# A change to a kernel

A Trainium2 kernel in raw Bass. Each change is traced through the code before it is run; then its result is given, and at the end why.

## The inputs

From the reference program:

~~~python
kernel_name = 'mk_seq_postln_d1_jaxref_r8_0fd8a5'
~~~

The reference program's inputs, by name, type and shape:

~~~text
L0_attn_x: float32 [32, 256, 128]
L0_attn_Ws: float32 [16, 128]
L0_attn_bs: float32 [16]
L0_attn_Wi: float32 [16, 128]
L0_attn_bi: float32 [16]
L0_attn_Wo: float32 [128, 16]
L0_attn_bo: float32 [128]
L0_attn_Wg: float32 [128, 128]
L0_attn_bg: float32 [128]
L0_attn_ln_w: float32 [128]
L0_attn_ln_b: float32 [128]
L0_attn_A: float32 [16, 16]
L0_ffn_gate_w: float32 [8, 128]
L0_ffn_gate_b: float32 [8]
L0_ffn_w1: float32 [8, 128, 176]
L0_ffn_b1: float32 [8, 176]
L0_ffn_w3: float32 [8, 128, 176]
L0_ffn_b3: float32 [8, 176]
L0_ffn_w2: float32 [8, 176, 128]
L0_ffn_b2: float32 [8, 128]
L0_ffn_sw1: float32 [128, 176]
L0_ffn_sb1: float32 [176]
L0_ffn_sw3: float32 [128, 176]
L0_ffn_sb3: float32 [176]
L0_ffn_sw2: float32 [176, 128]
L0_ffn_sb2: float32 [128]
~~~

## The kernel

This version passes the check below. Parts that the changes do not touch are left out, as marked.

~~~python
import concourse.bass as bass
from concourse import mybir
from contextlib import ExitStack
def rnn_gate_moe_block(nc, x, Ws, bs, Wi, bi, Wo, bo, Wg, bg, ln_w, ln_b, A,
                       gate_w, gate_b, w1, b1, w3, b3, w2, b2, sw1, sb1, sw3, sb3, sw2, sb2, out):
    fp32, bf16, int32 = mybir.dt.float32, mybir.dt.bfloat16, mybir.dt.int32
    ALU, ACT, AX = mybir.AluOpType, mybir.ActivationFunctionType, mybir.AxisListType
    B, S, D = x.shape
    N = A.shape[0]
    E, _, H = w1.shape
    P = 128
    STEPS = 16
    TOK = B * STEPS
    Q = TOK // P
    TILES = S // STEPS
    REST = H - P
# ... lines 17 to 19 left out
    CHUNKS = (8, 8)
    FIRST = [sum(CHUNKS[:c]) for c in range(len(CHUNKS))]
    LAST = [FIRST[c] + CHUNKS[c] - 1 for c in range(len(CHUNKS))]
    PAGE, HALF = 2 * P, 2
    PAGES = [(2 * TOK * t + E * (PAGE - 1)) // PAGE for t in CHUNKS]
    STRIDE = [TOK * t + PAGE for t in CHUNKS]
    ROW = D + 2
    DEST, GAIN = D, D + 1
    SLOTS_OUT = 2 * TOK * TILES
    W1A, W3A, WB, W2A, W2B, WIDE = 0, P, 2 * P, 3 * P, 4 * P, 5 * P
    BIAS = WB + REST
    REST3 = 64
    ONE, LARGE = 64, 64.0
    AT = dict(load=-48, in_stats=-38, in_rstd=-36, in_scale=-30, in_norm=-27, xnT=-19, xnT_out=-17, gate=-14, gate_out=-11, u=-5,
              ho=16, og=19, ogT=21, x1=23, mid_stats=24, mid_rstd=25, mid_norm=29, second=31, x1T=32, x1T_out=34,
              logits=40, logits_out=42, shared=37)
# ... lines 36 to 46 stand in the diff
    def pair(what, n):
        k, rest = divmod(n - ROUTE[what], STEPS)
        return k // 2 if rest == 0 and 0 <= k < TILES and k % 2 else None
    def chunk_of(k):
        return max(c for c in range(len(CHUNKS)) if FIRST[c] <= k)
    def closes(b):
# ... lines 53 to 59 stand in the diff
        for c in range(len(CHUNKS)):
# ... lines 61 to 78 stand in the diff
    SHARED_UNIT = {unit[2:4]: u for u, unit in enumerate(UNITS) if unit[1] == "shared"}
    UNIT_OF_PAGE = {unit[2]: u for u, unit in enumerate(UNITS) if unit[1] == "page"}
    BASE_PAGE = [sum(PAGES[:c]) for c in range(len(CHUNKS))]
    HELD = [(STEPS * k + AT["x1T"], STEPS * k + AT["x1T_out"] + 1) for k in range(TILES)]
    HELD += [(STEPS * k + ROUTE["rank"], STEPS * k + ROUTE["place"]) for k in range(1, TILES, 2)]
# ... lines 84 to 91 stand in the diff
                if slots:
                    slot["T"] = max(slot["T"], slots[-1]["xT"])
                while any(a < slot["T"] + step and slot["T"] < b or a == slot["T"] for a, b in HELD):
                    slot["T"] += 1
                slot["xT"] = max(slot["xT"], slot["T"] + step)
            if slots:
                old = slots[-1]
# ... lines 99 to 112 stand in the diff
                slot["send"] = max(slot["send"], slot["out"] + 1)
                for what in STAGES:
                    slot[what] = max(slot[what], old[what])
            slots.append(slot)
        return slots
# ... lines 118 to 123 stand in the diff
        return UNITS[UNIT_OF_PAGE[j]][0]
    SUM_AT = {}
# ... lines 126 to 138 stand in the diff
            first = STEPS * (2 * b + 1) + ROUTE["scatter"]
            rate = 2 if closes(b) else 1
            if n >= first:
                found += [(b, i) for i in range(4 * Q) if n == first + i // rate]
        return found
    xv = x.rearrange("b (k tq q) d -> k b tq (q d)", tq=STEPS // Q, q=Q)
    ov = out.rearrange("b (k tq q) d -> k b tq (q d)", tq=STEPS // Q, q=Q)
    with ExitStack() as ctx:
        def sb(name, shape, dt=fp32):
            return ctx.enter_context(nc.sbuf_tensor(name, shape, dt))
        def pb(name, shape=(P, TOK)):
            return ctx.enter_context(nc.psum_tensor(name, list(shape), fp32))
        def sem(name):
            return ctx.enter_context(nc.semaphore(name))
        xs = [nc.dram_tensor(f"xs{c}", (E * STRIDE[c] + PAGE, ROW), fp32).ap() for c in range(len(CHUNKS))]
        ys = nc.dram_tensor("ys", (SLOTS_OUT + PAGE, D), fp32).ap()
# ... lines 155 to 179 left out
        xt = [sb(f"xt{i}", [P, Q, D]) for i in range(NT)]
        xn = sb("xn", [P, Q, D])
# ... lines 182 to 188 left out
        yb = [sb(f"yb{k}", [P, Q, D]) for k in range(TILES)]
# ... lines 190 to 210 left out
        passed, jump = sb("passed", [1, max(PAGES), E]), sb("jump", [1, max(PAGES), E])
        expert_f, first_f = sb("expert_f", [1, max(PAGES)]), sb("first_f", [1, max(PAGES)])
        end_f = sb("end_f", [1, E])
        page_expert = [sb(f"page_expert{c}", [1, PAGES[c]], int32) for c in range(len(CHUNKS))]
        page_first = [sb(f"page_first{c}", [1, PAGES[c]], int32) for c in range(len(CHUNKS))]
        page_end = [sb(f"page_end{c}", [1, E], int32) for c in range(len(CHUNKS))]
        xp = [sb(f"xp{i}", [P, HALF, ROW]) for i in range(NX)]
        wp = [sb(f"wp{i}", [P, WIDE]) for i in range(NW)]
        xpT = [sb(f"xpT{i}", [D, PAGE]) for i in range(2)]
        t3a, t3b = [sb(f"t3a{i}", [P, PAGE]) for i in range(2)], [sb(f"t3b{i}", [REST, PAGE]) for i in range(2)]
        z, hid = [sb(f"z{i}", [P, 2 * PAGE]) for i in range(2)], [sb(f"hid{i}", [P, 2 * PAGE]) for i in range(NH)]
        yp = [sb(f"yp{i}", [P, HALF, D]) for i in range(NY)]
# ... lines 223 to 230 stand in the diff
        vectors_loaded, biases_loaded, rows_zeroed = sem("vectors_loaded"), sem("biases_loaded"), sem("rows_zeroed")
        state_weights_loaded, out_weights_loaded = sem("state_weights_loaded"), sem("out_weights_loaded")
        weights_zeroed, weights_loaded, gate_b_loaded = sem("weights_zeroed"), sem("weights_loaded"), sem("gate_b_loaded")
        biases_ready, packed_stored = sem("biases_ready"), sem("packed_stored")
        id_made, const_made, pool_step, consts_ready = sem("id_made"), sem("const_made"), sem("pool_step"), sem("consts_ready")
        setup_dve, setup_tr = sem("setup_dve"), sem("setup_tr")
        state_weights_ready, out_weights_ready = sem("state_weights_ready"), sem("out_weights_ready")
        x_loaded = [sem(f"x_loaded{i}") for i in range(NT)]
        bn_done = {w: sem(f"bn_done_{w}") for w in ("in", "mid", "out")}
        mv_ready = {w: sem(f"mv_ready_{w}") for w in ("in", "mid", "out")}
        pool_r = {w: sem(f"pool_r_{w}") for w in ("in", "mid", "out")}
        shift_ready = {w: sem(f"shift_ready_{w}") for w in ("in", "mid", "out")}
        normed = {w: sem(f"normed_{w}") for w in ("in", "mid", "out")}
        xnT_ps, xnT_ready, gate_ps, gate_ready = sem("xnT_ps"), sem("xnT_ready"), sem("gate_ps"), sem("gate_ready")
        h_ps, h_ready, ho_ps, og_ready, ogT_ps = sem("h_ps"), sem("h_ready"), sem("ho_ps"), sem("og_ready"), sem("ogT_ps")
        v_ready, second_copied, x1T_ps, x1T_ready = sem("v_ready"), sem("second_copied"), sem("x1T_ps"), sem("x1T_ready")
        lg_ps, lg_ready, route_step, th_ready = sem("lg_ps"), sem("lg_ready"), sem("route_step"), sem("th_ready")
        held_ready, rank_ps, place_ready, gain_ready = sem("held_ready"), sem("rank_ps"), sem("place_ready"), sem("gain_ready")
        count_ps, table_step, table_ready = sem("count_ps"), sem("table_step"), sem("table_ready")
        dest_made, pad_made, pad_stored = sem("dest_made"), sem("pad_made"), sem("pad_stored")
        xs_scattered = [sem(f"xs_scattered{b}") for b in range(TILES // 2)]
        xp_loaded, wp_loaded = [sem(f"xp_loaded{i}") for i in range(NX)], [sem(f"wp_loaded{i}") for i in range(NW)]
        xpT_ps, xpT_ready, w3_ps = sem("xpT_ps"), sem("xpT_ready"), sem("w3_ps")
        t3a_ready, t3b_ready = sem("t3a_ready"), sem("t3b_ready")
        za_ready, zb_ready, hid_ready, down_ps = sem("za_ready"), sem("zb_ready"), sem("hid_ready"), sem("down_ps")
# ... lines 256 to 262 stand in the diff
            if v > 0:
                eng.wait_ge(s, v)
        def step_cols(t):
            tq, q = divmod(t, Q)
            return slice(q * P + tq, (q + 1) * P, STEPS // Q)
        def x1_rows(k, c):
            first = (k % NE) * 2 * Q + c * Q
            return x1[:, first:first + Q, 0:D]
        PAIR_DONE = 16 * 4 * Q
        TABLE = 10
        def page_done(j):
            return 32 * (j // NY + 1)
        @block.sync
        def _(sp):
            def one_row(v):
                return v.rearrange("(a d) -> a d", a=1)
            def load_x(k):
                if k >= NT:
                    sp.wait_ge(v_ready, k - NT + 1)
                sp.dma_start(xt[k % NT][:, :, :].rearrange("p q d -> p (q d)"), xv[k]).then_inc(x_loaded[k % NT], 16)
            load_x(0)
            for dst, src in ((ws_t, Ws), (wi_t, Wi), (a_t, A), (wg_t, Wg)):
                sp.dma_start(dst[:, :], src).then_inc(state_weights_loaded, 16)
            load_x(1)
            sp.wait_ge(rows_zeroed, 1)
            for dst, src in ((wo_t[:, :], Wo), (gw_t[:, :], gate_w), (woT[N:N + 1, :], one_row(bo))):
                sp.dma_start(dst, src).then_inc(out_weights_loaded, 16)
            load_x(2)
            for r, at, width, src, ssrc in ((0, 0, P, b1[:, 0:P], sb1[0:P]), (1, 0, P, b3[:, 0:P], sb3[0:P]),
                                            (2, 0, REST, b1[:, P:H], sb1[P:H]), (3, REST3, REST, b3[:, P:H], sb3[P:H])):
                sp.dma_start(brow[r * (E + 1):r * (E + 1) + E, at:at + width], src).then_inc(biases_loaded, 16)
                sp.dma_start(brow[r * (E + 1) + E:(r + 1) * (E + 1), at:at + width], one_row(ssrc)).then_inc(biases_loaded, 16)
            sp.dma_start(gb[:, :], gate_b.partition_broadcast(P)).then_inc(gate_b_loaded, 16)
            sp.wait_ge(weights_zeroed, 1)
            for at, width, wsrc, ssrc in ((W1A, P, w1[:, :, 0:P], sw1[:, 0:P]), (W3A, P, w3[:, :, 0:P], sw3[:, 0:P]),
                                          (WB, REST, w1[:, :, P:H], sw1[:, P:H]), (WB + REST3, REST, w3[:, :, P:H], sw3[:, P:H])):
                sp.dma_start(weights[:, E, at:at + width], ssrc).then_inc(weights_loaded, 16)
                sp.dma_start(weights[:, 0:E, at:at + width], wsrc.rearrange("e d h -> d e h")).then_inc(weights_loaded, 16)
            for at, lo, hi in ((W2A, 0, P), (W2B, P, H)):
                sp.dma_start(weights[0:hi - lo, E, at:at + D], sw2[lo:hi, :]).then_inc(weights_loaded, 16)
                sp.dma_start(weights[0:hi - lo, 0:E, at:at + D], w2[:, lo:hi, :].rearrange("e h d -> h e d")).then_inc(weights_loaded, 16)
            sp.dma_start(weights[ONE:ONE + 1, 0:E, W2B:W2B + D], b2.rearrange("(a e) d -> a e d", a=1)).then_inc(weights_loaded, 16)
            sp.dma_start(weights[ONE:ONE + 1, E, W2B:W2B + D], one_row(sb2)).then_inc(weights_loaded, 16)
            def pads(c):
                sp.wait_ge(table_ready, c + 1)
# ... lines 308 to 311 left out
            def load_page(j, c):
                i = j - BASE_PAGE[c]
                if i == 0:
                    sp.wait_ge(pad_stored, 16 * (len(CHUNKS) + E * (c + 1)))
                    for b in range(FIRST[c] // 2, LAST[c] // 2 + 1):
                        sp.wait_ge(xs_scattered[b], PAIR_DONE)
                if j == 0:
                    sp.wait_ge(packed_stored, 16)
                first = sp.value_load(page_first[c][0:1, i:i + 1], min_val=0, max_val=E * STRIDE[c])
                if j >= NX:
                    sp.wait_ge(y_scattered[j % NY], page_done(j - NX))
                sp.dma_start(xp[j % NX][:, :, :].rearrange("p h f -> p (h f)"),
                             xs[c][bass.ds(first, PAGE), :].rearrange("(p h) f -> p (h f)", h=HALF)).then_inc(xp_loaded[j % NX], 16)
                expert = sp.value_load(page_expert[c][0:1, i:i + 1], min_val=0, max_val=E - 1)
                if j >= NW:
                    sp.wait_ge(down_ps, UNIT_OF_PAGE[j - NW] + 1)
                sp.dma_start(wp[j % NW][:, :], packed[bass.ds(expert, 1)].rearrange("a p f -> (a p) f")).then_inc(wp_loaded[j % NW], 16)
            loads = {page_start(j) - LOOK: (j, c) for c in range(len(CHUNKS))
                     for j in range(BASE_PAGE[c], BASE_PAGE[c] + PAGES[c])}
            firsts = {k: c for c, k in enumerate(FIRST)}
            for n in range(BEGIN, END):
                k = event("load", n)
                if k is not None and k >= 3:
                    load_x(k)
                if n == 14:
                    sp.wait_ge(biases_ready, 1)
                    sp.wait_ge(weights_loaded, 16 * 14)
                    sp.dma_start(packed.rearrange("e p f -> p e f"), weights[:, 0:E, :]).then_inc(packed_stored, 16)
                    sp.wait_ge(pad_made, 3)
                    for c in range(len(CHUNKS)):
                        sp.dma_start(xs[c][E * STRIDE[c]:E * STRIDE[c] + PAGE, :].rearrange("(p h) f -> p (h f)", h=HALF),
                                     pad[:, :, :].rearrange("p h f -> p (h f)")).then_inc(pad_stored, 16)
                for c in range(len(CHUNKS)):
                    if n == STEPS * LAST[c] + PAD_AT:
# ... lines 346 to 352 stand in the diff
                        for i in range(NY):
                            last = max(j for j in range(BASE_PAGE[c] + PAGES[c]) if j % NY == i)
                            sp.wait_ge(y_scattered[i], page_done(last))
                    wait(sp, ysum_ready, TURN[k] - NL + 1)
                    sp.dma_start(yl[TURN[k] % NL][:, :, :, :].rearrange("p q c d -> p (q c d)"),
                                 ys[2 * TOK * k:2 * TOK * (k + 1), :].rearrange("(p r) d -> p (r d)", p=P)).then_inc(yl_loaded[TURN[k] % NL], 16)
                k = event("second", n)
# ... lines 360 to 367 stand in the diff
            g.wait_ge(pool_step, 1)
            g.affine_select(out=ident[:, :], in_=ident[:, :], compare_op=ALU.not_equal, fill=1.0,
                            base=0, pattern=[[-1, P]], channel_multiplier=1).then_inc(id_made, 1)
            g.memset(neghalf[:, :], -0.5)
            g.memset(eps1[:, :], EPS)
            g.memset(eps4[:, :], 4 * EPS).then_inc(const_made, 1)
            g.wait_ge(const_made, 1)
            def constants():
                g.memset(bz[:, :, E:2 * E], FILLER)
                g.memset(best[:, :, 2:8], FILLER)
                g.memset(pad[:, :, 0:D], 0.0).then_inc(pad_made, 1)
                g.memset(pad[:, :, GAIN:ROW], 0.0).then_inc(pad_made, 1)
                g.iota(pad[:, :, DEST].bitcast(int32), pattern=[[1, HALF]], base=SLOTS_OUT, channel_multiplier=HALF).then_inc(pad_made, 1)
                for c in range(len(CHUNKS)):
                    g.iota(region_i[c][:, :], pattern=[[STRIDE[c] // P, E]], base=0, channel_multiplier=0)
                g.iota(at_i[:, :], pattern=[[PAGE, max(PAGES)]], base=0, channel_multiplier=0)
# ... lines 384 to 391 left out
            def rsqrt(w, turn, eps_t):
                g.wait_ge(mv_ready[w], turn + 1)
                wait(g, pool_r[w], 2 * turn)
                g.tensor_tensor(out=ve[w][:, :], in0=mv[w][turn % 2][:, :, 1], in1=eps_t[:, :], op=ALU.add).then_inc(pool_r[w], 1)
                g.wait_ge(pool_r[w], 2 * turn + 1)
                wait(g, normed[w], turn - 1)
                g.tensor_tensor(out=rstd[w][turn % 2][:, :], in0=ve[w][:, :], in1=neghalf[:, :], op=ALU.pow).then_inc(pool_r[w], 1)
            def scatter_in(b, i):
                t, rest = divmod(i, 2 * Q)
# ... lines 401 to 410 left out
            def scatter_out(j):
                g.wait_ge(evacuated, UNIT_OF_PAGE[j] + 1)
                for h in range(HALF):
                    g.indirect_dma_start(out=ys[:, :],
                                         out_offset=bass.IndirectOffsetOnAxis(ap=xp[j % NX][:, h, DEST:DEST + 1].bitcast(int32), axis=0),
                                         in_=yp[j % NY][:, h, :], in_offset=None,
                                         bounds_check=SLOTS_OUT - 1, oob_is_err=False).then_inc(y_scattered[j % NY], 16)
            for n in range(BEGIN, END):
                k = event("in_rstd", n)
                if k is not None:
# ... lines 421 to 424 left out
                if k is not None:
                    rsqrt("mid", k, eps4)
                k = event("second", n)
                if k is not None:
                    if k >= NE:
                        g.wait_ge(xs_scattered[(k - NE) // 2], PAIR_DONE)
                    first = (k % NE) * 2 * Q
                    dest = x1[:, first:first + 2 * Q, DEST].bitcast(int32).rearrange("p (c q) -> p c q", c=2)
                    g.iota(dest, pattern=[[1, 2], [2, Q]], base=2 * TOK * k, channel_multiplier=2 * Q).then_inc(dest_made, 1)
                for b, i in scatters(n):
# ... lines 435 to 441 stand in the diff
        def _(act):
            act.wait_ge(rows_zeroed, 1)
            for r, src in enumerate((bg, ln_w, ln_b, bs, bi)):
                act.dma_start(vrow[r:r + 1, 0:src.shape[0]], src.rearrange("(a d) -> a d", a=1)).then_inc(vectors_loaded, 16)
            act.wait_ge(const_made, 1)
            nc.scalar.activation(primer[:, :], neghalf[:, :], ACT.Silu)
            def normalize(w, turn, src, dst, groups):
                act.wait_ge(shift_ready[w], turn + 1)
                for q in groups:
                    ins = nc.scalar.activation(dst[:, q, :], src[:, q, :], ACT.Identity, scale=rstd[w][turn % 2][:, q:q + 1],
                                               bias=shift[w][turn % 2][:, q:q + 1])
                if groups[-1] == Q - 1:
                    ins.then_inc(normed[w], 1)
            def bias_of(u, col, height, base=0):
                if UNITS[u][1] == "shared":
                    return weights[base:base + height, E, BIAS + col:BIAS + col + 1]
                return wp[UNITS[u][2] % NW][base:base + height, BIAS + col:BIAS + col + 1]
            def third_a(u):
                wait(act, za_ready, u - 1)
                act.wait_ge(w3_ps, u + 1)
                nc.scalar.activation(t3a[u % 2][:, :], p3[:, 0:PAGE], ACT.Identity, bias=bias_of(u, 1, P)).then_inc(t3a_ready, 1)
            def third_b(u):
                wait(act, zb_ready, u - 1)
                act.wait_ge(wb_ps, u + 1)
                nc.scalar.activation(t3b[u % 2][:, :], ph[REST3:REST3 + REST, 0:PAGE], ACT.Identity,
                                     bias=bias_of(u, 3, REST, REST3)).then_inc(t3b_ready, 1)
            def silu(u):
                wait(act, down_ps, u - NH + 1)
                act.wait_ge(za_ready, u + 1)
                act.wait_ge(zb_ready, u + 1)
                nc.scalar.activation(hid[u % NH][:, :], z[u % 2][:, :], ACT.Silu).then_inc(hid_ready, 1)
            for n in range(BEGIN, END):
# ... lines 474 to 480 left out
                for q in range(Q):
                    k = event("in_norm", n, q)
                    if k is not None:
                        wait(act, xnT_ps, k)
                        normalize("in", k, xt[k % NT], xn, (q,))
                for h in range(2):
# ... lines 487 to 494 left out
                    if k is not None:
                        act.wait_ge(gate_ps, k + 1)
                        wait(act, og_ready, k - NG + 1)
# ... lines 498 to 500 left out
                    k = event("x1T_out", n, h)
                    if k is not None:
                        act.wait_ge(x1T_ps, k + 1)
                        if k >= NS:
                            act.wait_ge(lg_ps, k - NS + 1)
                            act.wait_ge(wb_ps, SHARED_UNIT[k - NS, 1] + 1)
                        ins = nc.scalar.activation(x1T[k % NS][:, cols], pt[:, cols], ACT.Identity)
                        if h:
                            ins.then_inc(x1T_ready, 1)
                b = pair("tanh", n)
                if b is not None:
                    act.wait_ge(route_step, 22 * b + 2)
                    nc.scalar.activation(ex8["th"][:, :, :], ex8["ls"][:, :, :], ACT.Tanh, scale=0.125).then_inc(th_ready, 1)
                for u, j in pages_at("xT", n):
                    act.wait_ge(xpT_ps, j + 1)
# ... lines 516 to 537 stand in the diff
            def link(ins):
                count_of[0] += 1
                ins.then_inc(setup_dve, 1)
                v.wait_ge(setup_dve, count_of[0])
            tt = nc.vector.tensor_tensor
            nc.vector.memset(vrow[:, :], 0.0)
            nc.vector.memset(brow[:, :], 0.0)
# ... lines 545 to 549 left out
            link(nc.vector.memset(hT[1][0:N, step_cols(STEPS - 1)], 0.0))
            def state_weights():
                v.wait_ge(state_weights_loaded, 16 * 4)
                link(tt(out=wsi_t[:, :], in0=ws_t[:, :], in1=wi_t[:, :], op=ALU.add))
# ... lines 554 to 586 left out
            def moments(w, src, turn):
                for q in range(Q):
                    ins = nc.vector.bn_stats(out=stats[w][turn % 2][:, q, :], in_=src[:, q, :])
                ins.then_inc(bn_done[w], 1)
                v.wait_ge(bn_done[w], turn + 1)
                for q in range(Q):
                    ins = nc.vector.bn_aggr(out=mv[w][turn % 2][:, q, :], in_=stats[w][turn % 2][:, q, :])
                ins.then_inc(mv_ready[w], 1)
            def scale(w, turn):
                v.wait_ge(pool_r[w], 2 * turn + 2)
                wait(v, normed[w], turn - 1)
# ... lines 598 to 604 left out
            def route_top(b):
# ... lines 606 to 608 left out
                tt(out=ex8["ls"][:, :, :], in0=lg[b % 2][:, :, :], in1=across(row["max"][:, :]), op=ALU.subtract).then_inc(route_step, 1)
            def route_exp(b):
                v.wait_ge(th_ready, b + 1)
                nc.vector.tensor_scalar(out=ex8["den"][:, :, :], in0=ex8["th"][:, :, :], scalar1=-1.0, scalar2=1.0,
                                        op0=ALU.mult, op1=ALU.add).then_inc(route_step, 1)
# ... lines 614 to 616 left out
                nc.vector.scalar_tensor_tensor(out=ex8["r1"][:, :, :], in0=ex8["th"][:, :, :], scalar=1.0, in1=ex8["rec"][:, :, :],
                                               op0=ALU.add, op1=ALU.mult).then_inc(route_step, 1)
                chained(b, 5)
                tt(out=ex8["r2"][:, :, :], in0=ex8["r1"][:, :, :], in1=ex8["r1"][:, :, :], op=ALU.mult).then_inc(route_step, 1)
                chained(b, 6)
                tt(out=ex8["ex"][:, :, :], in0=ex8["r2"][:, :, :], in1=ex8["r2"][:, :, :], op=ALU.mult).then_inc(route_step, 1)
            def route_score(b):
                chained(b, 7)
                nc.vector.tensor_reduce(out=row["sum"][:, :], in_=ex8["ex"][:, :, :], op=ALU.add, axis=AX.X).then_inc(route_step, 1)
# ... lines 626 to 628 left out
                tt(out=ex8["sc"][:, :, :], in0=ex8["ex"][:, :, :], in1=across(row["inv"][:, :]), op=ALU.mult).then_inc(route_step, 1)
# ... lines 630 to 632 left out
                tt(out=bz[:, :, 0:E], in0=ex8["sc"][:, :, :], in1=gb[:, :].unsqueeze(1).to_broadcast([P, J, E]),
                   op=ALU.add).then_inc(route_step, 1)
# ... lines 635 to 641 left out
            def route_take(b):
# ... lines 643 to 647 left out
                wait(v, rank_ps, b)
# ... lines 649 to 651 left out
                nc.vector.tensor_reduce(out=new[:, :], in_=sel[:, :, :].rearrange("p j e -> p e j"), op=ALU.add, axis=AX.X).then_inc(route_step, 1)
# ... lines 653 to 658 left out
                tt(out=ex8["wt"][:, :, :], in0=sel[:, :, :], in1=ex8["sc"][:, :, :], op=ALU.mult).then_inc(route_step, 1)
            def route_place(b):
# ... lines 661 to 666 left out
                nc.vector.tensor_reduce(out=both[:, :], in_=srow[:, :, :], op=ALU.add, axis=AX.X).then_inc(route_step, 1)
                chained(b, 19)
                tt(out=place[:, 0, :], in0=both[:, :], in1=place[:, 1, :], op=ALU.subtract).then_inc(route_step, 1)
                chained(b, 20)
                if 2 * b >= NE:
                    v.wait_ge(xs_scattered[(2 * b - NE) // 2], PAIR_DONE)
                nc.vector.tensor_copy(place_i[b % (NE // 2)][:, :, :], place[:, :, :]).then_inc(place_ready, 1)
            def route_weigh(b):
# ... lines 675 to 682 left out
                if 2 * b >= NE:
                    v.wait_ge(xs_scattered[(2 * b - NE) // 2], PAIR_DONE)
# ... lines 685 to 690 left out
            def table(c):
# ... lines 692 to 698 left out
                nc.vector.tensor_scalar(out=over[:, :], in0=count[:, :], scalar1=1.0 / PAGE, scalar2=(PAGE - 1) / (2 * PAGE),
                                        op0=ALU.mult, op1=ALU.add).then_inc(table_step, 1)
                then(2)
                nc.vector.tensor_copy(page_end[c][:, :], end_f[:, :])
                nc.vector.tensor_scalar(out=whole[:, :], in0=over[:, :], scalar1=ROUNDER, scalar2=None, op0=ALU.add).then_inc(table_step, 1)
                then(3)
                nc.vector.tensor_scalar(out=rounded[:, :], in0=whole[:, :], scalar1=-ROUNDER, scalar2=float(PAGE),
                                        op0=ALU.add, op1=ALU.mult).then_inc(table_step, 1)
                then(4)
                nc.vector.tensor_scalar(out=skip[:, :], in0=rounded[:, :], scalar1=-1.0, scalar2=float(STRIDE[c]), op0=ALU.mult, op1=ALU.add)
                tt(out=prod[:, :, :], in0=lower[:, :, :], in1=rounded[:, :].unsqueeze(1).to_broadcast([1, E, E]), op=ALU.mult).then_inc(table_step, 1)
                then(5)
                nc.vector.tensor_reduce(out=upto[:, :], in_=prod[:, :, :], op=ALU.add, axis=AX.X).then_inc(table_step, 1)
# ... lines 712 to 716 left out
                tt(out=jump[:, 0:n, :], in0=passed[:, 0:n, :], in1=skip[:, :].unsqueeze(1).to_broadcast([1, n, E]), op=ALU.mult).then_inc(table_step, 1)
                then(8)
                nc.vector.tensor_scalar(out=page_expert[c][:, :], in0=expert_f[:, 0:n], scalar1=float(E - 1), scalar2=None, op0=ALU.min)
                nc.vector.tensor_reduce(out=first_f[:, 0:n], in_=jump[:, 0:n, :], op=ALU.add, axis=AX.X).then_inc(table_step, 1)
                then(9)
                tt(out=first_f[:, 0:n], in0=first_f[:, 0:n], in1=at_f[:, 0:n], op=ALU.add).then_inc(table_step, 1)
# ... lines 723 to 727 left out
            def gate_a(u):
                wait(v, hid_ready, u - 1)
                v.wait_ge(t3a_ready, u + 1)
                v.wait_ge(w1_ps, u + 1)
                nc.vector.scalar_tensor_tensor(out=z[u % 2][:, 0:PAGE], in0=p1[:, 0:PAGE], scalar=packed_of(u)[:, BIAS:BIAS + 1],
                                               in1=t3a[u % 2][:, :], op0=ALU.add, op1=ALU.mult).then_inc(za_ready, 1)
            def gate_b(u):
                v.wait_ge(t3b_ready, u + 1)
                nc.vector.scalar_tensor_tensor(out=z[u % 2][0:REST, PAGE:2 * PAGE], in0=ph[0:REST, 0:PAGE],
                                               scalar=packed_of(u)[0:REST, BIAS + 2:BIAS + 3],
                                               in1=t3b[u % 2][:, :], op0=ALU.add, op1=ALU.mult).then_inc(zb_ready, 1)
            def result(u):
                v.wait_ge(down_ps, u + 1)
                y = py[:, 0:PAGE].rearrange("p (h d) -> p h d", h=HALF)
                if UNITS[u][1] == "shared":
                    k, half = UNITS[u][2:4]
                    v.wait_ge(normed["mid"], k + 1)
                    qs = slice(half * HALF, (half + 1) * HALF)
                    tt(out=yb[k][:, qs, :], in0=y, in1=x1_rows(k, 0)[:, qs, :], op=ALU.add).then_inc(evacuated, 1)
                else:
                    j = UNITS[u][2]
                    if j >= NY:
                        v.wait_ge(y_scattered[j % NY], page_done(j - NY))
                    tt(out=yp[j % NY][:, :, :], in0=y, in1=xp[j % NX][:, :, GAIN].unsqueeze(2).to_broadcast([P, HALF, D]),
                       op=ALU.mult).then_inc(evacuated, 1)
            for n in range(BEGIN, END):
# ... lines 754 to 756 left out
                if k is not None:
                    v.wait_ge(x_loaded[k % NT], 16 * (k // NT + 1))
# ... lines 759 to 767 left out
                if k is not None:
                    v.wait_ge(ho_ps, k + 1)
                    v.wait_ge(gate_ready, k + 1)
                    nc.vector.scalar_tensor_tensor(out=og[:, :], in0=gth[k % NG][:, :], scalar=1.0, in1=pu[k % 2][:, :],
                                                   op0=ALU.add, op1=ALU.mult).then_inc(og_ready, 1)
                k = event("x1", n)
                if k is not None:
                    v.wait_ge(ogT_ps, k + 1)
                    wait(v, normed["mid"], k - 1)
                    nc.vector.scalar_tensor_tensor(out=x1r[k % 2][:, :, :], in0=xt[k % NT][:, :, :], scalar=4.0,
                                                   in1=pu[k % 2][:, :].rearrange("p (q d) -> p q d", q=Q),
                                                   op0=ALU.mult, op1=ALU.add).then_inc(v_ready, 1)
# ... lines 780 to 784 left out
                if k is not None:
                    if k >= NE:
                        v.wait_ge(xs_scattered[(k - NE) // 2], PAIR_DONE)
                        v.wait_ge(second_copied, 16 * (k - NE + 1))
# ... lines 789 to 792 left out
                    ins.then_inc(normed["mid"], 1)
                k = event("logits_out", n)
                if k is not None:
                    v.wait_ge(lg_ps, k + 1)
                    nc.vector.tensor_copy(lg[k // 2 % 2][:, (k % 2) * Q:(k % 2 + 1) * Q, :],
                                          pm[:, 0:Q * E].rearrange("p (q e) -> p q e", q=Q)).then_inc(lg_ready, 1)
                for what, part in (("top", route_top), ("exp", route_exp), ("score", route_score), ("best", route_best),
                                   ("take", route_take), ("place", route_place), ("weigh", route_weigh)):
                    b = pair(what, n)
                    if b is not None:
                        part(b)
# ... lines 804 to 826 stand in the diff
        def _(pe):
            pe.wait_ge(id_made, 1)
            pe.wait_ge(setup_dve, 3)
            t = p1
            nc.tensor.transpose(t[:, 0:N], wsi_t[:, :], ident[0:N, 0:N])
            nc.tensor.transpose(t[:, 144:144 + D], wg_t[:, :], ident[:, :])
# ... lines 833 to 835 left out
            def other_weights():
                pe.wait_ge(out_weights_loaded, 16 * 3)
                nc.tensor.transpose(p3[0:N, 16:16 + D], wo_t[:, :], ident[:, :])
# ... lines 839 to 862 left out
            def unit_of(u):
                kind, a, g = UNITS[u][1:4]
# ... lines 865 to 867 left out
            def up_w3(u):
                kind, a = UNITS[u][1:3]
                w, src = unit_of(u)
                if u == 0:
                    pe.wait_ge(biases_ready, 1)
                if kind == "shared":
                    pe.wait_ge(x1T_ready, a + 1)
                else:
                    pe.wait_ge(wp_loaded[a % NW], 16 * (a // NW + 1))
                    pe.wait_ge(xpT_ready, a + 1)
                wait(pe, t3a_ready, u)
                nc.tensor.matmul(p3[:, 0:PAGE], w[:, W3A:W3A + P], src, start=True, stop=True).then_inc(w3_ps, 1)
            def up_w1(u):
                w, src = unit_of(u)
                wait(pe, za_ready, u)
                nc.tensor.matmul(p1[:, 0:PAGE], w[:, W1A:W1A + P], src, start=True, stop=True).then_inc(w1_ps, 1)
            def up_rest(u):
                w, src = unit_of(u)
                wait(pe, zb_ready, u)
                nc.tensor.matmul(ph[:, 0:PAGE], w[:, WB:WB + P], src, start=True, stop=True).then_inc(wb_ps, 1)
            def down(u, h):
                w = unit_of(u)[0]
                wait(pe, evacuated, u)
# ... lines 891 to 896 left out
            def first_after(what, then, k):
                return sum(STEPS * i + AT[what] < STEPS * k + AT[then] for i in range(TILES))
            def transposer_free(n):
                wait(pe, x1T_ready, sum(STEPS * k + AT["x1T"] < n for k in range(TILES)))
                wait(pe, place_ready, sum(STEPS * (2 * b + 1) + ROUTE["rank"] < n for b in range(TILES // 2)))
                counts = sum(STEPS * k + ROUTE["count"] < n for k in LAST)
                wait(pe, table_step, TABLE * (counts - 1) + 1)
                wait(pe, xpT_ready, sum(slot["T"] < n for slot, unit in zip(SLOT, UNITS) if unit[1] == "page"))
            for n in range(BEGIN, END):
                if n == -2:
                    other_weights()
                if 0 <= n < STEPS * TILES:
                    k, t = divmod(n, STEPS)
                    before = hT[k % 2 if t else 1 - k % 2][:, step_cols((t - 1) % STEPS)]
# ... lines 911 to 917 stand in the diff
                        down(u, 1)
                k = event("xnT", n)
                if k is not None:
                    pe.wait_ge(normed["in"], k + 1)
                    wait(pe, lg_ready, first_after("logits", "xnT", k))
                    four_transposes(pm, lambda q: xn[:, q, :], xnT_ps)
                k = event("gate", n)
                if k is not None:
# ... lines 926 to 930 left out
                if k is not None:
                    nc.tensor.matmul(pm[:, PAGE:TOK], wgT[:, :], xnT[k % 2][:, PAGE:TOK], start=True, stop=True).then_inc(gate_ps, 1)
                k = event("u", n)
                if k is not None:
                    wait(pe, v_ready, k - 1)
# ... lines 936 to 940 left out
                if k is not None:
                    pe.wait_ge(h_ready, STEPS * (k + 1))
# ... lines 943 to 953 left out
                if k is not None:
                    pe.wait_ge(normed["mid"], k + 1)
# ... lines 956 to 958 left out
                if k is not None:
                    pe.wait_ge(x1T_ready, k + 1)
                    pe.wait_ge(gate_ready, first_after("gate", "logits", k))
                    wait(pe, lg_ready, k)
                    for q in range(Q):
                        ins = nc.tensor.matmul(pm[:, q * E:(q + 1) * E], x1T[k % NS][:, q * P:(q + 1) * P], gwT[:, :],
# ... lines 965 to 967 left out
                if b is not None:
# ... lines 969 to 971 left out
                if b is not None and closes(b):
                    transposer_free(n)
                    nc.tensor.matmul(pt[:, J * E:J * E + E], ones[:, :], held[b % 2][:, :], start=True, stop=True,
                                     skip_group_check=True).then_inc(count_ps, 1)
                for u, j in pages_at("T", n):
                    pe.wait_ge(xp_loaded[j % NX], 16 * (j // NX + 1))
                    transposer_free(n)
                    wait(pe, xpT_ready, j)
# ... lines 980 to 991 stand in the diff
    import numpy as _np
    import concourse.bacc as _bacc
    from concourse import mybir as _mybir
    from concourse.bass_utils import run_bass_kernel_spmd as _run
    nc = _bacc.Bacc("TRN2", target_bir_lowering=False, num_devices=1)
    arrays, args = {}, []
    for name in [f"L0_attn_{n}" for n in _INS] + [f"L0_ffn_{n}" for n in _FFN]:
        a = _np.ascontiguousarray(inputs[name])
        arrays[f"in_{name}"] = a
        args.append(nc.dram_tensor(f"in_{name}", a.shape, _mybir.dt.from_np(a.dtype), kind="ExternalInput").ap())
    shape = arrays["in_L0_attn_x"].shape
    args.append(nc.dram_tensor("out", shape, _mybir.dt.float32, kind="ExternalOutput").ap())
# ... lines 1004 to 1006 left out
~~~

## The check

Each version is built for the chip and then run in the instruction-level simulator with its race detector on. The run must end, and the outputs must be finite and agree with the reference within bounds. A version can fail by a data race, a semaphore race, a deadlock, NaN or inf, wrong values, a read of memory that it has not written, or a refusal by the build. The simulator fills memory that was never written with NaN and refuses most reads of bytes that still belong to an earlier tile. The race detector takes semaphore waits and drains, with what follows from them, as order. Queue order serves between TensorE's matmuls and transposes, except in the row-tile case below; on another engine it does not order a compute instruction's write after an earlier compute instruction's read, whatever the distance. It also counts as data races, when nothing orders them, two engines on one PSUM bank and 32-partition quadrant, reads included; two matmuls from different row tiles of one tiling mode into one bank and quadrant; and two Pool instructions in which different Q7 cores both read or both write the same 16 partitions, the cores being counted from each operand's start partition. A wait on an engine's compute instruction covers its earlier compute instructions. Most reads of SBUF or PSUM bytes last written under another tensor's name are refused, padding included.

## Change 1, to the kernel above

~~~diff
--- before.py
+++ after.py
@@ -36,11 +36,12 @@
     ROUTE = dict(top=44, tanh=46, exp=48, score=50, best=52, take=54, rank=57, place=59, weigh=60, count=60, table=61, scatter=62)
     PAD_AT, PAGE_AT = 63, 74
     LOOK = 4
-    NX, NW, NH, NY, NT, NE, NL, NG, NS = 10, 7, 3, 5, 5, 8, 5, 3, 3
+    NX, NW, NH, NY, NT, NE, NL, NG, NS = 10, 7, 3, 5, 5, 8, 5, 3, 6
+    LATE, HELD_BACK = 10, 4
     STAGES = ("T", "xT", "w3a", "w1a", "wb", "t3a", "za", "t3b", "zb", "silu", "down", "down_too", "out", "send")
     SPARSE = dict(zip(STAGES, (0, 0, 1, 2, 3, 3, 4, 5, 6, 8, 10, 11, 13, 14)))
-    MIXED = dict(zip(STAGES, (0, 1, 2, 2, 3, 3, 3, 4, 4, 5, 6, 6, 7, 8)))
-    DENSE = dict(zip(STAGES, (0, 1, 2, 2, 2, 3, 3, 3, 3, 3, 4, 4, 4, 5)))
+    MIXED = dict(zip(STAGES, (0, 1, 3, 3, 4, 4, 5, 5, 6, 7, 9, 9, 10, 11)))
+    DENSE = dict(zip(STAGES, (0, 0, 1, 1, 1, 1, 1, 1, 1, 1, 3, 3, 3, 4)))
     def event(what, n, after=0):
         k, rest = divmod(n - AT[what] - after, STEPS)
         return k if rest == 0 and 0 <= k < TILES else None
@@ -53,7 +54,7 @@
         return 2 * b + 1 in LAST
     def lay_out_units():
         start = {}
-        for k in range(TILES):
+        for k in range(TILES - HELD_BACK):
             for g in range(2):
                 start[STEPS * k + AT["shared"] + 8 * g] = ("shared", k, g)
         j = 0
@@ -61,18 +62,25 @@
             lo = STEPS * LAST[c] + PAGE_AT
             if c + 1 < len(CHUNKS):
                 hi = STEPS * LAST[c + 1] + PAGE_AT
-                free = [n for n in range(lo, hi) if n not in start]
-                chain = [n for n in free if n < STEPS * TILES]
-                after = [n for n in free if n >= STEPS * TILES]
-                late = min(len(after), 15)
-                early = PAGES[c] - late
-                slots = [chain[i * len(chain) // early] for i in range(early)]
-                slots += [after[i * len(after) // late] for i in range(late)] if late else []
+                chain = [n for n in range(lo, STEPS * TILES) if n not in start]
+                after = [n for n in range(max(lo, STEPS * TILES), hi) if n not in start]
+                early = PAGES[c] - LATE
+                for i in range(early):
+                    start[chain[i * len(chain) // early]] = ("page", j, c)
+                    j += 1
+                shared = [("shared", k, g) for k in range(TILES - HELD_BACK, TILES) for g in range(2)]
+                units = len(shared) + LATE
+                for i in range(units):
+                    if i * LATE // units < (i + 1) * LATE // units:
+                        what = ("page", j, c)
+                        j += 1
+                    else:
+                        what = shared.pop(0)
+                    start[after[i * len(after) // units]] = what
             else:
-                slots = list(range(lo, lo + PAGES[c]))
-            for n in slots:
-                start[n] = ("page", j, c)
-                j += 1
+                for n in range(lo, lo + PAGES[c]):
+                    start[n] = ("page", j, c)
+                    j += 1
         return [(n, *start[n]) for n in sorted(start)]
     UNITS = lay_out_units()
     UNIT_AT = {unit[0]: u for u, unit in enumerate(UNITS)}
@@ -84,8 +92,8 @@
     HELD += [(STEPS * k + ROUTE["count"], STEPS * k + ROUTE["table"]) for k in LAST]
     def lay_out_stages():
         slots = []
-        for n, kind, *_ in UNITS:
-            pace = SPARSE if n < STEPS * LAST[0] + PAGE_AT - 1 else MIXED if n < STEPS * TILES else DENSE
+        for n, kind, *rest in UNITS:
+            pace = SPARSE if n < STEPS * LAST[0] + PAGE_AT - 1 else MIXED if n < STEPS * LAST[-1] + PAGE_AT else DENSE
             slot = {what: n + pace[what] for what in STAGES}
             if kind == "page":
                 step = pace["xT"] - pace["T"]
@@ -99,14 +107,15 @@
                 if kind == "shared":
                     slot["T"] = slot["xT"] = old["xT"]
                 slot["w3a"] = max(slot["w3a"], old["t3a"], slot["xT"] + (kind == "page"))
+                slot["w3a"] = max(slot["w3a"], STEPS * rest[0] + AT["x1T_out"] + 1) if kind == "shared" else slot["w3a"]
                 slot["w1a"] = max(slot["w1a"], old["za"], slot["w3a"])
                 slot["wb"] = max(slot["wb"], old["zb"])
                 slot["wb"] = max(slot["wb"], slot["w1a"])
-                slot["t3a"] = max(slot["t3a"], slot["w3a"] + 1)
-                slot["za"] = max(slot["za"], slot["t3a"], slot["w1a"] + 1)
-                slot["t3b"] = max(slot["t3b"], slot["wb"] + 1, slot["t3a"])
+                slot["t3a"] = max(slot["t3a"], slot["w3a"])
+                slot["za"] = max(slot["za"], slot["t3a"], slot["w1a"], slots[-2]["silu"] if len(slots) > 1 else 0)
+                slot["t3b"] = max(slot["t3b"], slot["wb"], slot["t3a"])
                 slot["zb"] = max(slot["zb"], slot["t3b"], slot["za"])
-                slot["silu"] = max(slot["silu"], slot["zb"])
+                slot["silu"] = max(slot["silu"], slot["zb"], slots[-NH]["down_too"] if len(slots) >= NH else 0)
                 slot["down"] = max(slot["down"], slot["silu"] + 1, old["out"])
                 slot["down_too"] = max(slot["down_too"], slot["down"])
                 slot["out"] = max(slot["out"], slot["down_too"])
@@ -118,6 +127,8 @@
     SLOT = lay_out_stages()
     def stage(what, n):
         return [u for u, slot in enumerate(SLOT) if slot[what] == n]
+    def units_at(n, *whats):
+        return [u for u, slot in enumerate(SLOT) if any(slot[what] == n for what in whats)]
     def pages_at(what, n):
         return [(u, UNITS[u][2]) for u in stage(what, n) if UNITS[u][1] == "page"]
     def page_start(j):
@@ -126,13 +137,13 @@
     for c in range(len(CHUNKS)):
         done = SLOT[UNIT_OF_PAGE[BASE_PAGE[c] + PAGES[c] - 1]]["send"] + 4
         for i in range(CHUNKS[c]):
-            SUM_AT[FIRST[c] + i] = done + (4 * i if c + 1 < len(CHUNKS) else i)
+            SUM_AT[FIRST[c] + i] = done + (4 * i if c + 1 < len(CHUNKS) else 2 * i)
     SUM_SLOT = {n: k for k, n in SUM_AT.items()}
     SUM_ORDER = sorted(SUM_AT, key=SUM_AT.get)
     TURN = {k: i for i, k in enumerate(SUM_ORDER)}
     def summed(n, after):
         return SUM_SLOT.get(n - after)
-    BEGIN, END = -40, max(SUM_AT.values()) + 8
+    BEGIN, END = -40, max(SUM_AT.values()) + 12
     def scatters(n):
         found = []
         for b in range(TILES // 2):
@@ -223,8 +234,7 @@
         yl = [weights[:, 0:E, :].rearrange("p e f -> p (e f)")[:, i * 2 * TOK:(i + 1) * 2 * TOK].rearrange(
             "p (q c d) -> p q c d", q=Q, c=2) for i in range(NL)]
         ysum = sb("ysum", [P, Q, D])
-        yo = [sb(f"yo{i}", [P, Q, D]) for i in range(2)]
-        yn = [sb(f"yn{i}", [P, Q, D]) for i in range(2)]
+        yo, yn = xt[0:3], [*xt[3:5], xn]
         pu = [pb(f"pu{i}") for i in range(2)]
         pm = pb("pm")
         pt, p1, p3, ph, py = pb("pt"), pb("p1"), pb("p3"), pb("ph"), pb("py")
@@ -256,7 +266,7 @@
         w1_ps, wb_ps = sem("w1_ps"), sem("wb_ps")
         evacuated, y_scattered = sem("evacuated"), [sem(f"y_scattered{i}") for i in range(NY)]
         yl_loaded, ysum_ready, yo_ready = [sem(f"yl_loaded{i}") for i in range(NL)], sem("ysum_ready"), sem("yo_ready")
-        out_stored = [sem(f"out_stored{i}") for i in range(2)]
+        out_stored = [sem(f"out_stored{i}") for i in range(3)]
         consts_set = sem("consts_set")
         block = ctx.enter_context(nc.Block())
         def wait(eng, s, v):
@@ -346,7 +356,7 @@
                         pads(c)
                 if n in loads:
                     load_page(*loads[n])
-                k = summed(n, -1)
+                k = summed(n, -2)
                 if k is not None:
                     c = chunk_of(k)
                     if k in firsts:
@@ -360,8 +370,8 @@
                 if k is not None:
                     sp.wait_ge(normed["mid"], k + 1)
                     sp.dma_start(x1_rows(k, 1), x1_rows(k, 0)).then_inc(second_copied, 16)
-            for i in range(2):
-                sp.wait_ge(out_stored[i], 16 * (TILES // 2))
+            for i in range(3):
+                sp.wait_ge(out_stored[i], 16 * len(range(i, TILES, 3)))
         @block.gpsimd
         def _(g):
             g.memset(ident[:, :], 0.0).then_inc(pool_step, 1)
@@ -435,7 +445,7 @@
                     scatter_in(b, i)
                 for u, j in pages_at("send", n):
                     scatter_out(j)
-                k = summed(n, 1)
+                k = summed(n, 2)
                 if k is not None:
                     rsqrt("out", TURN[k], eps1)
         @block.scalar
@@ -516,22 +526,25 @@
                     if j >= 2:
                         act.wait_ge(wb_ps, UNIT_OF_PAGE[j - 2] + 1)
                     nc.scalar.activation(xpT[j % 2][:, :], pt[:, 0:PAGE], ACT.Identity).then_inc(xpT_ready, 1)
-                for u in stage("t3a", n):
-                    third_a(u)
-                for u in stage("t3b", n):
-                    third_b(u)
-                for u in stage("silu", n):
-                    silu(u)
-                k = summed(n, 1)
-                if k is not None:
-                    i = TURN[k]
-                    wait(act, out_stored[i % 2], 16 * (i // 2))
-                    normalize("out", i, yo[i % 2], yn[i % 2], range(Q))
-                k = summed(n, 2)
+                for u in units_at(n, "t3a", "t3b", "silu"):
+                    if SLOT[u]["t3a"] == n:
+                        third_a(u)
+                    if SLOT[u]["t3b"] == n:
+                        third_b(u)
+                    if SLOT[u]["silu"] == n:
+                        silu(u)
+                for q in range(Q):
+                    k = summed(n, 4 + q)
+                    if k is not None:
+                        i = TURN[k]
+                        if q == 0:
+                            wait(act, out_stored[i % 3], 16 * (i // 3))
+                        normalize("out", i, yo[i % 3], yn[i % 3], (q,))
+                k = summed(n, 7)
                 if k is not None:
                     i = TURN[k]
                     act.wait_ge(normed["out"], i + 1)
-                    act.dma_start(ov[k], yn[i % 2][:, :, :].rearrange("p q d -> p (q d)")).then_inc(out_stored[i % 2], 16)
+                    act.dma_start(ov[k], yn[i % 3][:, :, :].rearrange("p q d -> p (q d)")).then_inc(out_stored[i % 3], 16)
         @block.vector
         def _(v):
             count_of = [0]
@@ -804,23 +817,30 @@
                 b = pair("table", n)
                 if b is not None and closes(b):
                     table(chunk_of(2 * b))
-                for u in stage("za", n):
-                    gate_a(u)
-                for u in stage("zb", n):
-                    gate_b(u)
                 for u in stage("out", n):
                     result(u)
+                for u in units_at(n, "za", "zb"):
+                    if SLOT[u]["za"] == n:
+                        gate_a(u)
+                    if SLOT[u]["zb"] == n:
+                        gate_b(u)
                 k = summed(n, 0)
                 if k is not None:
                     i = TURN[k]
                     v.wait_ge(yl_loaded[i % NL], 16 * (i // NL + 1))
+                    wait(v, yo_ready, i)
                     tt(out=ysum[:, :, :], in0=yl[i % NL][:, :, 0, :], in1=yl[i % NL][:, :, 1, :], op=ALU.add).then_inc(ysum_ready, 1)
+                k = summed(n, 1)
+                if k is not None:
+                    i = TURN[k]
                     v.wait_ge(ysum_ready, i + 1)
-                    wait(v, normed["out"], i - 1)
-                    tt(out=yo[i % 2][:, :, :], in0=ysum[:, :, :], in1=yb[k][:, :, :], op=ALU.add).then_inc(yo_ready, 1)
-                    v.wait_ge(yo_ready, i + 1)
-                    moments("out", yo[i % 2], i)
-                k = summed(n, 1)
+                    wait(v, normed["out"], i - 2)
+                    tt(out=yo[i % 3][:, :, :], in0=ysum[:, :, :], in1=yb[k][:, :, :], op=ALU.add).then_inc(yo_ready, 1)
+                k = summed(n, 2)
+                if k is not None:
+                    v.wait_ge(yo_ready, TURN[k] + 1)
+                    moments("out", yo[TURN[k] % 3], TURN[k])
+                k = summed(n, 3)
                 if k is not None:
                     scale("out", TURN[k])
         @block.tensor
@@ -911,7 +931,7 @@
                     wait(pe, h_ready, n)
                     nc.tensor.matmul(pu[k % 2][:, step_cols(t)], aT[:, :], before, start=False, stop=True,
                                      skip_group_check=True).then_inc(h_ps, 1)
-                for u in sorted({*stage("down", n), *stage("down_too", n)}):
+                for u in units_at(n, "down", "down_too"):
                     if SLOT[u]["down"] == n:
                         down(u, 0)
                     if SLOT[u]["down_too"] == n:
@@ -980,12 +1000,13 @@
                     for h in range(HALF):
                         ins = nc.tensor.transpose(pt[:, h * P:(h + 1) * P], xp[j % NX][:, h, 0:D], ident[:, :])
                     ins.then_inc(xpT_ps, 1)
-                for u in stage("w3a", n):
-                    up_w3(u)
-                for u in stage("w1a", n):
-                    up_w1(u)
-                for u in stage("wb", n):
-                    up_rest(u)
+                for u in units_at(n, "w3a", "w1a", "wb"):
+                    if SLOT[u]["w3a"] == n:
+                        up_w3(u)
+                    if SLOT[u]["w1a"] == n:
+                        up_w1(u)
+                    if SLOT[u]["wb"] == n:
+                        up_rest(u)
 _INS = ["x", "Ws", "bs", "Wi", "bi", "Wo", "bo", "Wg", "bg", "ln_w", "ln_b", "A"]
 _FFN = ["gate_w", "gate_b", "w1", "b1", "w3", "b3", "w2", "b2", "sw1", "sb1", "sw3", "sb3", "sw2", "sb2"]
 def kernel(**inputs):
~~~

### Trace

1. The hunks, in order.
 - NS goes 3 to 6; LATE and HELD_BACK are new; the MIXED and DENSE paces change.
 - `lay_out_units` puts the shared units of tiles 12..15 among ten late pages.
 - `lay_out_stages` moves the MIXED limit and edits the w3a, t3a, za, t3b and silu bounds. `units_at` is new.
 - Chunk 1 sums are spaced by 2; END grows.
 - yo and yn become views of xt[0:3], xt[3:5] and xn; out_stored has three semaphores.
 - SP loads yl two slots early, and Pool takes `rsqrt` at +2.
 - ACT and PE issue per unit. ACT normalizes at +4..+7 and stores at +7.
 - DVE puts `result` first and splits the sum over +0..+3.

2. Layout. The tensors fit TOK = 512, Q = 4 and E = 8 (yl needs 5*1024 = 5120 floats, and E*WIDE = 5120), so PAGES = 10232//256 = 39. For c = 0, lo = 186 and hi = 314. Shared starts inside 186..255 are 189, 197, 205, 213 and 221, so `chain` has 65 entries for 29 pages and no index repeats. `after` has 58 entries for 18 units. Pages fall at i = 1,3,5,7,8,10,12,14,16,17, ten of them; shared units fall at i = 0,2,4,6,9,11,13,15, eight. The last page, j = 38, starts at 256+54 = 310. Chunk 1 takes 314..352. Every unit is placed once.

3. Do the held shared units still find their operands? x1T for k = 12..15 sits in slots 0..3 of six and has no later writer. The write for k = 15 waits for `SHARED_UNIT[9, 1]`, an early unit, so there is no cycle. Result reads x1 slots 4..7 (NE = 8), whose next writer would be k = 20. Their weights are in row E, outside the yl view 0:E. The w3a bound for k = 15 is 275, and its units start at 297 and 304.

4. Switch to DENSE. Unit 310 (MIXED): T 310, xT 311, w3a and w1a 313, wb 314, za and t3b 315, zb 316, silu 317, down 319, out 320, send 321.
 Unit 314: T and xT 314, w3a and w1a 315, wb 316, za 315, zb 316, silu 317, down and out 320.
 Unit 315: w3a, w1a and wb 316, za and zb 317, silu 317, down 320. Unit 316: wb, za and zb 317, silu 319, down 320. Unit 317: silu 320, down 321. From unit 320 on, silu is n+1 and down is n+3.

5. Can ACT block on xT? It waits for `wb_ps` of page j-2, and no layout bound states this. The tight case is xT(316) at 316, which needs wb(314), also at 316. PE reaches it after T(316), which needs the copy of page 315. wb(314) needs zb(310), which needs t3b(310), issued by ACT at 315, before the blocking xT. In steady DENSE, wb(j-2) is at n-1. In MIXED, pages start at least 2 apart, so wb(j-2) is at about n and xT at n+1. A page pushed out of an x1T window at phase 0 gets T 3, wb 5, and the second following page copies at 6. No cycle appears.

6. Equal slots for producer and consumer. At 320 PE runs down(314), (315), (316). Each needs the previous result, which DVE now issues before its gates, and silu from 317 or 319. ACT silu(317), (318), (319) need those downs. za(319) needs silu(317). The waits named here follow slot, then unit, so they close no cycle among themselves. The new bounds match the real waits: `slots[-2]["silu"]` matches hid_ready u-1, and `slots[-NH]["down_too"]` matches down_ps u-2. Result for page j needs send(j-5): unit 318 at 321 needs unit 310's scatter at 321, which stands first on Pool and needs only out(310).

7. pt bank. With step 0 two pages could share one T slot; `wait(pe, xpT_ready, j)` holds the second until the first copy. DENSE starts at 314, past the last window (300..301).

8. SP. The load of page 321 at 317 waits for down(314) at 320, which needs no later load. Chunk 0 sums start at 325. At 323 SP waits for scatters sent by 321. Chunk 1's last send is 356, so its sums are 360, 362, .., 374. END = 386 covers 374+7.

9. Aliases. DVE first writes xt[0] at 326. The last x1 read is at 240+23 = 263. DVE queue order would not cover a write after that read, but `v.wait_ge(ysum_ready, i + 1)` comes after it and covers all earlier DVE work. ACT's old xt reads precede t3a increments on which DVE waited. The x loads were waited for through x_loaded. ACT's writes to xt[3], xt[4] and xn come after `shift_ready`, with the DVE history behind it; that history includes PE signals later than the xn transposes. yb is written for all tiles before 360. The names remain xt and xn.

10. Sum rings at spacing 2. ysum(i) waits yo_ready i, so the single buffer is free. yo(i) waits normed i-2, meaning turn i-3 is finished, which fits three buffers. stats and mv reuse: scale(i-2) sits at SUM(i)-1, and the ysum wait at SUM(i)+1 covers its mv read before moments(i). Pool's rstd write waits normed i-1, and shift does the same.

11. Does the interleaved normalization deadlock? Pool rsqrt(i) at SUM+2 waits for quarter 3 of turn i-2, at SUM+3 on ACT. Ahead of it stand quarters 0 and 1 of turn i-1, needing scale(i-1) and rsqrt(i-1), which wait on turn i-3 only. Quarter 3 of i-3 stands behind quarter 1 of i-2, needing rsqrt(i-2). The chain always runs backwards. normed is incremented only by quarter 3, in turn order.

12. Output. Turn i waits out_stored[i%3] at 16*(i//3), and the store waits normed i+1. One store per semaphore is in flight. The final counts are 6, 5 and 5 stores, matching `len(range(i, TILES, 3))`.

13. Space and banks. x1T adds 3*2 KiB per partition; yo and yn give back 4*2 KiB. PSUM is untouched. One semaphore is added.

14. Weighing. The riskiest new access is the write of yo into xt[0:3]; it closes by `v.wait_ge(ysum_ready, i + 1)` together with `wait(v, normed["out"], i - 2)`. The densest ordering risk is xT against wb near 314..317, and it traced clean. The remaining doubt is some unhandled collision in the MIXED stretch. The forecast is that the version passes.

Verdict before the run: it passes the check (chance of passing: 82 in 100).

### Result

The version passed the check.

## Why change 1 passed

A near version deadlocked:

~~~text
DeadlockException: Deadlock detected!
simulate(): machine quiescent with 5 timeline(s) still parked — deadlock:
  Core 0: ACT waits for PE, PE waits for DVE, DVE waits for ACT.
  Core 0: ACT is stuck at I-5887 (EventSemaphore, just before kernel.py:482): down_ps (Sem198) is 71 and must be >= 72. PE I-11732 (Matmult, kernel.py:913) would add 1, but comes 5 instructions after I-11726, where PE is stuck; 38 more instructions would add to it.
[cut]
~~~

From that version to this one (the hunks that bear on the fault; 4 others are left out):

~~~diff
--- before.py
+++ after.py
@@ -113,8 +113,8 @@
                 slot["wb"] = max(slot["wb"], slot["w1a"])
                 slot["t3a"] = max(slot["t3a"], slot["w3a"])
-                slot["za"] = max(slot["za"], slot["t3a"], slot["w1a"])
+                slot["za"] = max(slot["za"], slot["t3a"], slot["w1a"], slots[-2]["silu"] if len(slots) > 1 else 0)
                 slot["t3b"] = max(slot["t3b"], slot["wb"], slot["t3a"])
                 slot["zb"] = max(slot["zb"], slot["t3b"], slot["za"])
-                slot["silu"] = max(slot["silu"], slot["zb"])
+                slot["silu"] = max(slot["silu"], slot["zb"], slots[-NH]["down_too"] if len(slots) >= NH else 0)
                 slot["down"] = max(slot["down"], slot["silu"] + 1, old["out"])
                 slot["down_too"] = max(slot["down_too"], slot["down"])
~~~

The tightest place is the switch from MIXED to DENSE. ACT runs `silu(u)` behind `wait(act, down_ps, u - NH + 1)`, and with NH = 3 the value 72 means u = 74, the page started at 317. It needs `down` of unit 71, the page started at 314. That `down` sits in slot 320, because it follows the `out` of page 310.

The layout now bounds silu by `slots[-NH]["down_too"]`, so page 317's silu also lands in slot 320. ACT has then already issued the t3a of page 318, in slot 319.

The near version lacks that term, so its silu falls in slot 318. Its message fits: ACT is stuck with down_ps at 71, needing 72. The counts agree: 71 done, one more and 38 further make 110 units.

The rest of the cycle is likely, since the message gives only engines for it. DVE at 319 needs page 318's `t3a_ready`, which is behind the parked silu. The `result` of page 310 at 320 therefore never comes, and PE's `wait(pe, evacuated, u)` holds `down`.

The rule comes from the code's semaphore waits and the message: a parked wait holds everything behind it on its engine. The added `slots[-2]["silu"]` term mirrors `wait(v, hid_ready, u - 1)` in the same way. No run isolates either term.

On a chip. No chip run of this version is shown, and a pass in the simulator leaves that open.

The trace in hindsight. Steps 4 and 6 decided it: they compute silu of page 317 at 320, down of page 314 at 320, and match both new bounds to the real waits. Step 13's x1T size and the operand sizes in step 2 rest on left-out definitions. The result settles the doubt about a collision in the MIXED stretch, and steps 5 and 11's claims of no cycle, for this simulator. Step 9's alias of yo onto xt and step 10's ring of three also passed the race detector.

To carry over. When a static per-engine schedule is tightened, check that each stage's slot is bounded by the slot of every stage it waits for, or that the waits not so bounded close no cycle, buffer-reuse waits such as hid's ring of NH included, above all where the pace changes.
